# A change to a kernel

A Trainium2 kernel in raw Bass. Each change is traced through the code before it is run; then its result is given, and at the end why.

## The inputs

From the reference program:

~~~python
kernel_name = 'mk_seq_postln_d1_jaxref_r4_b46bf4'
~~~

The reference program's inputs, by name, type and shape:

~~~text
L0_attn_x: float32 [2, 2048, 256]
L0_attn_w_qkv: float32 [768, 256]
L0_attn_w_o: float32 [256, 256]
L0_attn_ln1_g: float32 [256]
L0_attn_ln1_b: float32 [256]
L0_attn_ln2_g: float32 [256]
L0_attn_ln2_b: float32 [256]
L0_attn_mlp_w1: float32 [1024, 256]
L0_attn_mlp_b1: float32 [1024]
L0_attn_mlp_w2: float32 [256, 1024]
L0_attn_mlp_b2: float32 [256]
L0_ffn_wqkv: float32 [2, 256, 1536]
L0_ffn_q_scale: float32 [2, 64]
L0_ffn_k_scale: float32 [2, 64]
L0_ffn_wo: float32 [2, 512, 256]
L0_ffn_ln_g: float32 [2, 256]
L0_ffn_ln_b: float32 [2, 256]
L0_ffn_w1: float32 [2, 256, 1364]
L0_ffn_b1: float32 [2, 1364]
L0_ffn_w2: float32 [2, 682, 256]
L0_ffn_b2: float32 [2, 256]
~~~

## The kernel

This version passes the check below. Parts that the changes do not touch are left out, as marked.

~~~python
from contextlib import ExitStack
import concourse.bass as bass
import numpy as np
from concourse import mybir
F32 = mybir.dt.float32
F32R = mybir.dt.float32r
I32 = mybir.dt.int32
ALU = mybir.AluOpType
ACT = mybir.ActivationFunctionType
AX = mybir.AxisListType
P = 128
B, SEQ, D = 2, 2048, 256
TOK = B * SEQ
NCH = TOK // P
U = 4
# ... lines 16 to 25 left out
BIG = 3.0e38
class Attention:
# ... lines 28 to 37 left out
        self.WCOLS = KD * self.QKV + self.KO * D
    def head(self, p, i):
        row, tiles = p % self.HPT, 2 * (p // self.HPT)
        return (tiles + i) * self.HPT + row
ATT_A = Attention(heads=16, dim=16, rows=32, row_step=32)
ATT_B = Attention(heads=8, dim=64, rows=64, row_step=64)
class Mlp:
    def __init__(self, hidden, gated, turns, z_banks, first_z_banks, early):
        self.H, self.gated = hidden, gated
        self.TURNS, self.Y = turns, turns[2:6]
        self.Z, self.FIRST_Z = z_banks, first_z_banks
        self.EARLY = early
        self.NF = -(-hidden // P)
        self.rows = [min(P, hidden - P * f) for f in range(self.NF)]
        self.FULL = hidden // P * P
        self.REST = hidden - self.FULL
        self.LAST = 64 + self.REST
        self.IN = 2 * self.FULL + self.LAST if gated else hidden
        self.WCOLS = KD * self.IN + self.NF * D
MLP_A = Mlp(4 * D, False, (0, 4, 5, 6, 7, 3), (1, 2), (0, 1), 4)
MLP_B = Mlp(int(D * 4 * 2 / 3), True, (0, 2, 6, 7, 1, 3), (4, 5), (0, 2), 2)
WA = max(ATT_A.WCOLS, ATT_B.WCOLS)
WM = max(MLP_A.WCOLS, MLP_B.WCOLS)
A_FIRST, A_LAST = -4, NCH + 2
def a_chunk(n):
    return 0 <= n < NCH
def a_batch_first(n):
    return n % (NCH // B) == 0
def a_keys(n):
    before, now = (n - 1) % 3, n % 3
    lo, hi = min(before, now), max(before, now)
    return slice(lo, hi + 1, hi - lo), (0 if now == lo else 1)
A_PIECES = (0, 1, 3, 4, 2, 5, 6, 7)
def a_round(i):
    return i // 4, i % 4
def a_heads_bank(n):
    return 7 if n == NCH - 1 else 1
def a_out_step(n, part):
    return 3 * n + 1 + part + {(NCH - 2, 2): 1, (NCH - 1, 0): -1}.get((n, part), 0)
def a_steps():
    return range(A_FIRST, A_LAST)
B_FIRST, B_LAST = -3, NCH + 2
def b_chunk(n):
    return 0 <= n < NCH
def b_batch_first(n):
    return n % (NCH // B) == 0
def b_out(n):
    return {NCH - 4: 1, NCH - 3: 6, NCH - 1: 5}.get(n, 4)
def b_projected(n, part):
    return [(1, 2, 5), (3, 4, 6)][n][part] if n < 2 else 3 * n + (2, 1, 3)[part]
def b_steps():
    return range(B_FIRST, B_LAST)
def build(nc, io):
    x_state = nc.dram_tensor("x_state", ((LAYERS + 1) * TOK, D), F32, kind="Internal").ap()
    x_state_sh = nc.dram_tensor("x_state_sh", ((LAYERS + 1) * (TOK + P), P), F32, kind="Internal").ap()
    x_mid = nc.dram_tensor("x_mid", (TOK, D), F32, kind="Internal").ap()
    x_mid_sh = nc.dram_tensor("x_mid_sh", (TOK + P, P), F32, kind="Internal").ap()
    inverse_rows = nc.dram_tensor("inverse_rows", (2 * 32, P), F32, kind="Internal").ap()
    ctx = ExitStack()
    with ctx:
        def sbuf(name, shape, dt=F32, at=ctx):
            return at.enter_context(nc.sbuf_tensor(name, shape, dt))
        def sem(name):
            return ctx.enter_context(nc.semaphore(name))
        psum = ctx.enter_context(nc.psum_tensor("psum", [P, 8, 512], F32))
        bank = [psum[:, i, :] for i in range(8)]
        work = bank[0:3]
        scores = bank[3:5]
        probs_t = bank[5:7]
        heads_out = bank[7]
# ... lines 108 to 141 left out
        head_t, a_o = rope_in[:, 2:4, :].rearrange("p a d -> p (a d)"), mask[:]
# ... lines 143 to 181 left out
        a_probs = sbuf("a_probs", [P, 2, 4, P], at=a_ctx)
# ... lines 183 to 211 left out
        SA = sems("a", """load0 load1 load2 load3 res0 res1 store0 store1 params phase_set
            ln_step ln_rstd z_ready xt_ready h32_ready h_hi h_lo
            projected v_copied qk_twice stack_t kt_hi kt_lo qt_rounded qt_ready
            scores_ready max_ready exp_ready pt_ready pt_copied select_ready pv_done head_copied
            out_steps o_ready o_hi o_lo y_ready""")
        SB = sems("b", """load0 load1 load2 load3 res0 res1 store0 store1 params
            xt_ready h_hi h_lo projected v_copied q_squared k_squared norm2_part norm2_ready rnorm_ready
            rope_ready q_parts k_parts q_rot k_rot qk_t kt_hi qt_hi kt_copied qt_copied
            scores_ready max_ready exp_ready pt_ready pt_act pt_dve pv_done
# ... lines 221 to 352 left out
        def sp_mlp(sp, c, S, layer, opening=False):
            def token_rows(ap, start, cols=slice(0, D), n=GT):
# ... lines 355 to 358 left out
            def load(t_local, slot):
# ... lines 360 to 365 left out
                sp.dma_start(halves[0], token_rows(x_mid, t_local * GT, slice(0, P))).then_inc(s, 16)
                sp.dma_start(halves[1], token_rows(x_mid_sh, t_local * GT, slice(0, P))).then_inc(s, 16)
                sp.dma_start(halves[2], token_rows(x_mid, t_local * GT, slice(P, D))).then_inc(s, 16)
            def store_sum(t_local, t):
                if c is MLP_B and layer + 1 < LAYERS:
                    sp.dma_start(token_rows(x_state, (layer + 1) * TOK + t_local * GT), g_new[:]).then_inc(S["store"], 16)
                    sp.dma_start(token_rows(x_state_sh, (layer + 1) * (TOK + P) + t_local * GT + 1, slice(0, P)),
                                 g_new[:, :, P:D]).then_inc(S["store"], 16)
            def store(t_local, t):
                sp.wait_ge(S["fin_ready"], fin(c, t) + 1)
                if c is MLP_A:
                    sp.dma_start(token_rows(x_state, t_local * GT), g_fin[:]).then_inc(S["store"], 16)
                    sp.dma_start(token_rows(x_state_sh, t_local * GT + 1, slice(0, P)), g_fin[:, :, P:D]).then_inc(S["store"], 16)
# ... lines 379 to 453 left out
        def a_out(n):
            return bank[3 if n < NCH - 3 else 2]
# ... lines 456 to 459 left out
        def pe_attention_a(pe):
            c, S = ATT_A, SA
            W0, W1, W2, O = bank[0], bank[1], bank[2], bank[3]
# ... lines 463 to 466 left out
            def transpose_z(m):
# ... lines 468 to 474 left out
                for k in range(KD):
                    mm = nc.tensor.transpose(W1[:, k * P:k * P + P], z[:, k * P:k * P + P], ident[:])
                mm.then_inc(S["xt_ready"], 1)
            def project(out, c0, w):
                for k in range(KD):
                    mm = product3(out[:, 0:w], h_hi[:, k * P:k * P + P], h_lo[:, k * P:k * P + P],
                                  wqkv_hi[:, k, c0:c0 + w], wqkv_lo[:, k, c0:c0 + w], k == 0, k == KD - 1)
                return mm
            def project_qk(n):
                if n == 0:
                    pe.wait_ge(wa_split, 4)
                pe.wait_ge(S["h_hi"], n + 1)
                pe.wait_ge(S["h_lo"], n + 1)
                if n > 0:
                    pe.wait_ge(S["kt_lo"], n)
                project(W0, 0, 512).then_inc(S["projected"], 1)
            def project_v(n):
                if n == 0:
                    pe.wait_ge(wa_split, 6)
                pe.wait_ge(S["qk_twice"], 2 * n + 2)
                project(W0, 512, 256).then_inc(S["projected"], 1)
            def transpose_tiles(out, twice):
                src = twice[:].rearrange("p h s d -> p (h s d)")
                for t in range(4):
                    mm = nc.tensor.transpose(out[:, t * P:t * P + P], src[:, t * P:t * P + P], ident[:])
                mm.then_inc(S["stack_t"], 1)
            def transpose_k(n):
                pe.wait_ge(S["v_copied"], n + 1)
                transpose_tiles(W0, k_twice)
            def transpose_q(n):
                pe.wait_ge(S["qk_twice"], 2 * n + 2)
                pe.wait_ge(S["h32_ready"], min(n + 2, NCH))
                if n > 0:
                    pe.wait_ge(S["qt_ready"], n)
                if n > 2:
                    pe.wait_ge(S["o_lo"], n - 2)
                transpose_tiles(W1, q_twice)
            def scores(n, p):
# ... lines 513 to 523 stand in the diff
                            out = bank[4 + g][:, j * 256:j * 256 + 256].rearrange("p (a k) -> p a k", a=2)
                            if a_batch_first(n):
                                mm = nc.tensor.matmul(out[:, now, :], q_t[rows, t, n % 2, :], k_t[part][rows, t, n % 3, :],
                                                      start=part == 0, stop=part == 1)
# ... lines 528 to 534 stand in the diff
                    pe.wait_ge(S["pt_copied"], i)
                for k in range(4):
                    mm = nc.tensor.transpose(W2[:, k * P:k * P + P], a_probs[:, i % 2, k, :], ident[:])
                mm.then_inc(S["pt_ready"], 1)
            def values(n, p):
                if n + p > 0:
                    pe.wait_ge(S["head_copied"], 2 * n + p)
                if p == 0:
                    pe.wait_ge(S["v_copied"], n + 1)
                    if a_chunk(n - 2):
                        pe.wait_ge(S["y_ready"], min(n - 1, NCH - 3))
                pe.wait_ge(S["select_ready"], 4 * n + 2 * p + 2)
                blocks = [(n, p_now)] if a_batch_first(n) else [(n - 1, p_before), (n, p_now)]
                for j in range(2):
                    t = 2 * p + j
# ... lines 550 to 556 stand in the diff
                pe.wait_ge(S["head_copied"], 2 * n + 2)
                pe.wait_ge(S["qt_ready"], min(n + 3, NCH))
                if 0 < n < NCH - 1:
                    pe.wait_ge(S["o_lo"], n)
                for r in range(4):
                    mm = nc.tensor.transpose(bank[a_heads_bank(n)][:, r * P:r * P + P], head_t[:, r * P:r * P + P], ident[:])
                mm.then_inc(S["out_steps"], 1)
            def transpose_o(n):
                pe.wait_ge(S["o_ready"], 2 * n + 2)
                if n == NCH - 3:
                    pe.wait_ge(MA["h32_ready"], KD)
                for k in range(KD):
                    mm = nc.tensor.transpose(bank[a_heads_bank(n)][:, D + k * P:D + k * P + P], a_o[:, k * P:k * P + P], ident[:])
                mm.then_inc(S["out_steps"], 1)
            def out_project(n):
                if n == 0:
                    pe.wait_ge(wa_split, SPLIT)
                pe.wait_ge(S["o_hi"], n + 1)
                pe.wait_ge(S["o_lo"], n + 1)
                if n < NCH - 3:
                    pe.wait_ge(S["head_copied"], 2 * n + 4)
                else:
                    pe.wait_ge(S["pt_copied"], 4 * NCH)
                if n > NCH - 3:
                    pe.wait_ge(S["y_ready"], n)
                for k in range(KD):
                    mm = product3(a_out(n)[:, 0:D], a_o_hi[:, k * P:k * P + P], a_o_lo[:, k * P:k * P + P],
                                  wo_hi[:, k, :], wo_lo[:, k, :], k == 0, k == KD - 1)
                mm.then_inc(S["out_steps"], 1)
            for s in a_steps():
                if s == NCH:
                    break
                if a_chunk(s):
                    scores(s, 0)
                if a_chunk(s - 1):
                    transpose_probs(4 * s - 1)
                if a_chunk(s - 2) and s < NCH - 1:
                    transpose_o(s - 2)
                if s == NCH - 1:
                    pe.wait_ge(S["kt_lo"], NCH)
                    pe.wait_ge(S["qt_ready"], NCH)
                    pe.wait_ge(S["o_ready"], 2 * (NCH - 3) + 2)
                    pe_mlp(pe, MLP_A, MA, None, opening="z")
                if s == -1:
                    project_qk(0)
                if a_chunk(s + 2):
                    transpose_z(s + 2)
                if a_chunk(s + 1) and s > -1:
                    project_qk(s + 1)
                if a_chunk(s):
                    transpose_probs(4 * s)
                if a_chunk(s - 1):
                    values(s - 1, 1)
                if a_chunk(s):
                    scores(s, 1)
                    transpose_probs(4 * s + 1)
                if a_chunk(s + 1):
                    project_v(s + 1)
                    transpose_q(s + 1)
                if s == NCH - 1:
                    transpose_o(NCH - 3)
                elif a_chunk(s - 2):
                    out_project(s - 2)
                if a_chunk(s + 1):
                    transpose_k(s + 1)
                if a_chunk(s):
                    transpose_probs(4 * s + 2)
                    values(s, 0)
                if a_chunk(s - 1) and s < NCH - 1:
                    transpose_heads(s - 1)
            transpose_probs(4 * NCH - 1)
            pe_mlp(pe, MLP_A, MA, None, opening=0)
            out_project(NCH - 3)
            transpose_heads(NCH - 2)
            values(NCH - 1, 1)
            transpose_o(NCH - 2)
            pe_mlp(pe, MLP_A, MA, None, opening=1)
            transpose_heads(NCH - 1)
            out_project(NCH - 2)
            pe_mlp(pe, MLP_A, MA, None, opening=2)
            transpose_o(NCH - 1)
            pe_mlp(pe, MLP_A, MA, None, opening=3)
            out_project(NCH - 1)
        def pe_attention(pe, layer, opening=False):
            c, S, g0 = ATT_B, SB, layer * NCH
            W0, W1, W2, O = bank[0], bank[2], bank[1], bank[3]
            mlp, behind = mlp_behind(layer)
            early = [bank[i] for i in mlp.Z]
            wqkv_hi = wa_hi[:, 0:KD * c.QKV].rearrange("p (k n) -> p k n", k=KD)
            wqkv_lo = wa_lo[:, 0:KD * c.QKV].rearrange("p (k n) -> p k n", k=KD)
            wo_hi = wa_hi[:, KD * c.QKV:c.WCOLS].rearrange("p (k n) -> p k n", k=c.KO)
            wo_lo = wa_lo[:, KD * c.QKV:c.WCOLS].rearrange("p (k n) -> p k n", k=c.KO)
            def transpose_x(n):
                pe.wait_ge(S[f"load{n % U}"], b_load_count(layer, n))
                if n == 2:
                    pe.wait_ge(S["v_copied"], g0 + 1)
                    if layer > 0:
                        pe.wait_ge(behind["y_added"], 4 * NGRP * layer - 1)
                if n == 3:
                    pe.wait_ge(S["h_lo"], g0 + 3)
                if n > 3:
                    pe.wait_ge(S["v_copied"], g0 + n - 1)
                src = x_in[:, n % U, :, :].rearrange("p a d -> p (a d)")
                out = early[0][:, n * D:n * D + D] if n < 2 else W2
                for k in range(KD):
                    mm = nc.tensor.transpose(out[:, k * P:k * P + P], src[:, k * P:k * P + P], ident[:])
                mm.then_inc(S["xt_ready"], 1)
            def project(n, part, out):
                for k in range(KD):
                    mm = product3(out[:], b_h_hi[:, n % 2, k * P:k * P + P], b_h_lo[:, n % 2, k * P:k * P + P],
                                  wqkv_hi[:, k, part * 512:part * 512 + 512], wqkv_lo[:, k, part * 512:part * 512 + 512],
                                  k == 0, k == KD - 1)
                mm.then_inc(S["projected"], 1)
# ... lines 670 to 686 left out
            def project_v(n):
# ... lines 688 to 693 left out
                project(n, 2, (early[0], O, W2)[min(n, 2)])
            def transpose_rotated(n, i):
# ... lines 696 to 698 left out
                for t in range(4):
                    mm = nc.tensor.transpose(out[:, t * P:t * P + P], rot[i][:, t * P:t * P + P], ident[:])
                mm.then_inc(S["qk_t"], 1)
            def scores(n, r):
# ... lines 703 to 711 left out
                pair, now = a_keys(n)
                at = n % 3 if b_batch_first(n) else pair
                for j in range(2):
                    t = 2 * r + j
                    outs = []
                    for b in range(2):
                        out = bank[4 + 2 * r + b][:, j * 256:j * 256 + 256].rearrange("p (a k) -> p a k", a=2)
                        outs.append(out[:, now, :] if b_batch_first(n) else out)
                    for q, k, first, last in ((q_t_hi, k_t_hi, True, False), (q_t_hi, k_t_lo, False, False),
                                              (q_t_lo, k_t_hi, False, True)):
                        for b in range(2):
                            rows = slice(64 * b, 64 * b + 64)
                            mm = nc.tensor.matmul(outs[b], q[rows, t, :], k[rows, t, at, :], start=first, stop=last)
                mm.then_inc(S["scores_ready"], 1)
            def transpose_probs(n, r):
                i = 2 * (g0 + n) + r
                pe.wait_ge(S["exp_ready"], i + 1)
                if n == NCH - 1 and r == 1:
                    pe.wait_ge(S["y_ready"], g0 + NCH - 2)
                now = a_keys(n)[1]
                for k in range(4):
                    for half in (now,) if b_batch_first(n) else (0, 1):
                        at = (k % 2) * 256 + half * P
                        mm = nc.tensor.transpose(bank[4 + 2 * r + k // 2][:, at:at + P], b_probs[:, r, k, half, :], ident[:])
                mm.then_inc(S["pt_ready"], 1)
            def values(n, r):
                i = 2 * (g0 + n) + r
                pe.wait_ge(S["pt_act"], i + 1)
                pe.wait_ge(S["pt_dve"], i + 1)
                if r == 0:
                    pe.wait_ge(S["v_copied"], g0 + max(n + 1, 2))
                    if n > 0:
                        pe.wait_ge(S["o_scaled"], g0 + n)
                now = a_keys(n)[1]
                blocks = [(n, now)] if b_batch_first(n) else [(n - 1, 1 - now), (n, now)]
                for j in range(2):
                    t = 2 * r + j
                    for m, half in blocks:
                        for b in range(2):
                            rows, h = slice(64 * b, 64 * b + 64), 2 * t + b
                            mm = nc.tensor.matmul(O[rows, t * P:t * P + P], v_tok[m % U][:, h * 64:h * 64 + 64],
                                                  b_pt[:, r, 2 * j + b, half, :], start=(m == blocks[0][0]), stop=(m == n),
                                                  tile_position=(0, 64 * b))
                mm.then_inc(S["pv_done"], 1)
            def out_project(n):
# ... lines 757 to 766 left out
                for k in range(c.KO):
                    mm = product3(bank[b_out(n)][:, 0:D], b_o_hi[:, k * P:k * P + P], b_o_lo[:, k * P:k * P + P],
                                  wo_hi[:, k, :], wo_lo[:, k, :], k == 0, k == c.KO - 1)
                mm.then_inc(S["wo_ready"], 1)
# ... lines 771 to 782 left out
            for s in b_steps():
# ... lines 784 to 786 left out
                if b_chunk(s - 1):
                    values(s - 1, 0)
                    values(s - 1, 1)
# ... lines 790 to 827 left out
        def hidden_bank(c, f, part=0):
            return bank[c.TURNS[(2 * f + part if c.gated else f) % 6]]
        def z_bank(c, t, k):
            return bank[(c.FIRST_Z if t % NGRP == 0 else c.Z)[k]]
        B_LOWS = [("u_lo_dve", 1), ("u_lo_pool", 1), ("u_lo_dve", 2), ("u_lo_pool", 2), ("u_lo_pool", 3), ("u_lo_dve", 3)]
        def pe_mlp(pe, c, S, layer, opening=None):
# ... lines 834 to 837 left out
            y_banks = [[bank[i] for i in c.Y[0:2]], [bank[i] for i in c.Y[2:4]]]
            def transpose_z(t, banks):
                pe.wait_ge(S["z_ready"], t + 1)
                for k in range(KD):
                    for i in range(4):
                        mm = nc.tensor.transpose(bank[banks[k]][:, i * P:i * P + P], g_z[:, i, k * P:k * P + P], ident[:])
                mm.then_inc(S["xt_ready"], 1)
            def hidden(t, f, steady):
# ... lines 846 to 857 left out
                for out, c0, w in targets:
                    for k in range(KD):
                        mm = product3(out[0:w, :], w1_hi[:, k, c0:c0 + w], w1_lo[:, k, c0:c0 + w],
                                      g_h_hi[:, k, :], g_h_lo[:, k, :], k == 0, k == KD - 1)
                    mm.then_inc(S["in_ready"], 1)
            def down(t, half):
# ... lines 864 to 868 left out
                for f in range(c.NF):
# ... lines 870 to 877 left out
                    for i in range(2):
                        ch = 2 * half + i
                        at, y = slice(ch * P, ch * P + P), y_banks[half][i][:, 0:D]
                        if r == P:
                            mm = product3(y, u_hi[:, f, at], u_lo[:, f, at], w2_hi[:, f, :], w2_lo[:, f, :], f == 0, f == c.NF - 1)
                        else:
                            nc.tensor.matmul(y, u_hi[0:c.LAST, f, at], w2_hi[0:c.LAST, f, :], start=False, stop=False)
                            mm = nc.tensor.matmul(y, u_hi[0:c.LAST, f, at], w2_lo[0:c.LAST, f, :], start=False, stop=True)
                mm.then_inc(S["y_ready"], 1)
# ... lines 887 to 932 left out
        def piece(cols, i):
            w = -(-cols // SPLIT)
            return slice(i * w, min(cols, i * w + w))
        def split_low(eng, engine, raw, lo, hi, hi_done, done, cols, i, before, turn=None):
# ... lines 937 to 939 left out
        def dve_attention_a(v):
            c, S = ATT_A, SA
            W0, W1, W2 = bank[0], bank[1], bank[2]
# ... lines 943 to 953 left out
                nc.vector.tensor_scalar_add(var_eps[:], mean_var[:, 1:2], EPS).then_inc(S["ln_step"], 1)
            def normalize(m):
                v.wait_ge(S["ln_rstd"], m + 1)
                if m > 0:
                    v.wait_ge(S["xt_ready"], m)
                nc.vector.tensor_scalar(z[:], x_of(m), mean_var[:, 0:1], rstd[:], ALU.subtract,
                                        ALU.mult).then_inc(S["z_ready"], 1)
            def gain_bias(m):
                if m == 0:
                    v.wait_ge(consts_loaded, 32)
                v.wait_ge(S["xt_ready"], m + 1)
                if m > 0:
                    v.wait_ge(S["h_lo"], m)
                if a_chunk(m - 4):
                    v.wait_ge(S["o_hi"], m - 3)
                for k in range(KD):
                    ins = nc.vector.tensor_scalar(h32[:, k * P:k * P + P], W1[:, k * P:k * P + P],
                                                  vec_a[:, k:k + 1], vec_a[:, 2 + k:3 + k], ALU.mult, ALU.add)
                ins.then_inc(S["h32_ready"], 1)
            def low_k_t(n):
                v.wait_ge(S["kt_hi"], n + 1)
                now = n % 3
                nc.vector.tensor_tensor(k_t[1][:, :, now, :], W0[:].rearrange("p (t q) -> p t q", q=P),
                                        k_t[0][:, :, now, :].bitcast(F32), ALU.subtract).then_inc(S["kt_lo"], 1)
            def finish_q_t(n):
                v.wait_ge(S["qt_rounded"], n + 1)
                if n == 0:
                    v.wait_ge(S["params"], 32)
                if n >= 2:
                    v.wait_ge(S["scores_ready"], 4 * (n - 2) + 4)
                nc.vector.scalar_tensor_tensor(q_t[:, :, n % 2, :], W1[:].rearrange("p (t q) -> p t q", q=P), row_kind[:, 0:1],
# ... lines 985 to 991 stand in the diff
                    v.wait_ge(consts_set, 1)
                v.wait_ge(S["scores_ready"], i + 1)
                data = big[:].unsqueeze(2).to_broadcast([P, 4, P]) if a_batch_first(n) else s[:, :, 1 - now, :]
                nc.vector.copy_predicated(s[:, :, now, :], picks, data).then_inc(S["max_ready"], 1)
                v.wait_ge(S["max_ready"], 2 * i + 1)
                nc.vector.tensor_reduce(a_neg_max[:, n % 2, r, :], s[:, :, now, :], AX.X, ALU.min).then_inc(S["max_ready"], 1)
            def normalize_heads(n):
                v.wait_ge(S["out_steps"], a_out_step(n, 0))
                src = bank[a_heads_bank(n)].rearrange("p (h d) -> p h d", d=32)
                nc.vector.reciprocal(a_inv[:], src[:, :, 16]).then_inc(S["o_ready"], 1)
                v.wait_ge(S["o_ready"], 2 * n + 1)
                nc.vector.tensor_tensor(heads(a_o), src[:, :, 0:16], a_inv[:].unsqueeze(2).to_broadcast([P, 16, 16]),
                                        ALU.mult).then_inc(S["o_ready"], 1)
            def split_o(n):
                v.wait_ge(S["o_hi"], n + 1)
                nc.vector.tensor_tensor(a_o_lo, bank[a_heads_bank(n)][:, D:2 * D], a_o_hi.bitcast(F32), ALU.subtract).then_inc(S["o_lo"], 1)
            def add_residual(n):
                v.wait_ge(S["out_steps"], a_out_step(n, 2))
                v.wait_ge(S[f"res{n % 2}"], 16 * (n // 2 + 1))
                v.wait_ge(S[f"store{n % 2}"], 16 + 16 * (n // 2))
                nc.vector.tensor_tensor(y_out[:, n % 2, :], a_out(n)[:, 0:D], x_res[:, n % 2, :], ALU.add).then_inc(S["y_ready"], 1)
            for s in a_steps():
                if s == NCH:
                    add_residual(NCH - 3)
                if a_chunk(s - 2) and s != NCH + 1:
                    normalize_heads(s - 2)
                if a_chunk(s):
                    maxima(4 * s)
                    maxima(4 * s + 1)
                if a_chunk(s + 2):
                    gain_bias(s + 2)
# ... lines 1023 to 1053 left out
        def dve_attention(v, layer, opening=False):
            c, S, g0 = ATT_B, SB, layer * NCH
            W0, W1, W2, O = bank[0], bank[2], bank[1], bank[3]
# ... lines 1057 to 1097 left out
            def maxima(n, r):
# ... lines 1099 to 1101 left out
                v.wait_ge(S["scores_ready"], i + 1)
                if i >= 2:
                    v.wait_ge(S["exp_ready"], i - 1)
                now = a_keys(n)[1]
                at = slice(now * P, now * P + P) if b_batch_first(n) else slice(0, 2 * P)
                for k in range(4):
                    out = masked[:, r, k, :, :].rearrange("p a q -> p (a q)")
                    src = bank[4 + 2 * r + k % 2][:, (k // 2) * 256:(k // 2) * 256 + 256]
                    ins = nc.vector.tensor_tensor_reduce(out[:, at], src[:, at], (mask if now else mask0)[:, at], -1.0, BIG,
                                                         ALU.add, ALU.min, neg_max[:, r, k:k + 1])
                ins.then_inc(S["max_ready"], 1)
            def copy_probs(n, r):
                i = 2 * (g0 + n) + r
                v.wait_ge(S["pt_ready"], i + 1)
                if i >= 2:
                    v.wait_ge(S["pv_done"], i - 1)
                b_copy_probs(nc.vector.tensor_copy, n, r, 1).then_inc(S["pt_dve"], 1)
            def invert_sums(n):
                v.wait_ge(S["exp_ready"], 2 * (g0 + n) + 2)
# ... lines 1121 to 1125 left out
            def scale_o(n):
                v.wait_ge(S[f"inv_spread{n % 2}"], 32 * ((g0 + n) // 2) + 32)
                v.wait_ge(S["pv_done"], 2 * (g0 + n) + 2)
# ... lines 1129 to 1132 left out
                nc.vector.tensor_tensor(b_o[:].rearrange("p (t q) -> p t q", q=P), O[:].rearrange("p (t q) -> p t q", q=P),
                                        b_inv_t[:, n % 2, :, :], ALU.mult).then_inc(S["o_scaled"], 1)
            def add_residual(n):
# ... lines 1136 to 1138 left out
                nc.vector.tensor_tensor(y_out[:, n % 2, :], bank[b_out(n)][:, 0:D], x_res[:, n % 2, :], ALU.add).then_inc(S["y_ready"], 1)
            if opening == 1:
                v.wait_ge(S["h_hi"], g0 + 2)
                nc.vector.tensor_tensor(b_h_lo[:].rearrange("p n d -> p (n d)"), bank[mlp_behind(layer)[0].Z[0]][:],
# ... lines 1143 to 1210 left out
        def b_copy_probs(copy, n, r, pair):
            src = bank[4 + 2 * r + pair].rearrange("p (k a q) -> p k a q", k=2, a=2)
            dst = b_pt[:, r, 2 * pair:2 * pair + 2, :, :]
            if b_batch_first(n):
                now = a_keys(n)[1]
                return copy(dst[:, :, now, :], src[:, :, now, :])
# ... lines 1217 to 1230 left out
        def dve_mlp(v, c, S, layer, opening=None):
# ... lines 1232 to 1235 left out
            def norm_stats(t, slot):
                v.wait_ge(S[f"load{slot}"], m_load_count(c, t, slot))
                for i in range(4):
                    ins = nc.vector.bn_stats(g_stats[:, i, :], ln_in(slot, i))
                ins.then_inc(S["stats"], 1)
                v.wait_ge(S["stats"], t + 1)
                for i in range(4):
                    ins = nc.vector.bn_aggr(g_mv[:, i, :], g_stats[:, i, :])
                ins.then_inc(S["aggr"], 1)
                v.wait_ge(S["aggr"], t + 1)
                nc.vector.tensor_scalar_add(g_ve[:], g_mv[:, :, 1], EPS).then_inc(S["var"], 1)
            def normalize(t, slot):
                v.wait_ge(S["rstd"], t + 1)
                for i in range(4):
                    ins = nc.vector.tensor_scalar(g_z[:, i, :], ln_in(slot, i), g_mv[:, i, 0:1],
                                                  g_rstd[:, i:i + 1], ALU.subtract, ALU.mult)
                ins.then_inc(S["z_ready"], 1)
# ... lines 1253 to 1281 left out
            def add_product(t, slot, half):
# ... lines 1283 to 1287 left out
                for i in range(2 * half, 2 * half + 2):
                    y = bank[c.Y[i]]
                    nc.vector.tensor_tensor(g_new[:, i, :], y[:, 0:D], g_sum[slot][:, i, :],
                                            ALU.add).then_inc(S["y_added"], 1)
            def add_old(t, slot, at=slice(0, 4)):
# ... lines 1293 to 1296 left out
            def finish_stats(t, slot, at=slice(0, 4), more=0):
                t = fin(c, t)
                v.wait_ge(S["f_sum"], t + 1 + more)
                for i in range(at.start, at.stop):
                    ins = nc.vector.bn_stats(f_stats[:, i, :], g_sum[slot][:, i, :])
                ins.then_inc(S["f_stats"], 1)
                v.wait_ge(S["f_stats"], t * 2 + 1 + 2 * more)
                for i in range(at.start, at.stop):
                    ins = nc.vector.bn_aggr(f_mv[:, i, :], f_stats[:, i, :])
                ins.then_inc(S["f_stats"], 1)
                v.wait_ge(S["f_stats"], t * 2 + 2 + 2 * more)
                nc.vector.tensor_scalar_add(f_ve[:, at], f_mv[:, at, 1], EPS).then_inc(S["f_var"], 1)
            def finish(t, slot, at=slice(0, 4), more=0):
# ... lines 1310 to 1316 left out
                for i in range(at.start, at.stop):
                    ins = nc.vector.tensor_scalar(g_fin[:, i, :], g_sum[slot][:, i, :], f_mv[:, i, 0:1],
                                                  f_rstd[:, i:i + 1], ALU.subtract, ALU.mult)
                ins.then_inc(S["fin_ready"], 1)
            def group(t, slot, more, steady=True):
# ... lines 1322 to 1352 left out
                if not more and next_layer(layer) >= LAYERS:
                    add_old(t, slot, slice(0, 2))
                    finish_stats(t, slot, slice(0, 2))
                    finish(t, slot, slice(0, 2))
                    add_product(t, slot, 1)
                    add_old(t, slot, slice(2, 4))
                    finish_stats(t, slot, slice(2, 4), 1)
                    finish(t, slot, slice(2, 4), 1)
# ... lines 1361 to 1397 left out
        def split_high(a, raw, hi, loaded, hi_done, cols, i, before):
            a.wait_ge(loaded, before * 16 + 16)
            at = piece(cols, i)
            nc.scalar.activation(hi[:, at], raw[:, at], ACT.Copy).then_inc(hi_done, 1)
        def act_attention_a(a):
            c, S = ATT_A, SA
            W0, W1, W2, O = bank[0], bank[1], bank[2], bank[3]
            def h_high(m):
# ... lines 1406 to 1408 left out
                nc.scalar.activation(h_hi, h32[:], ACT.Copy).then_inc(S["h_hi"], 1)
            def copy_twice(n, i):
                a.wait_ge(S["projected"], 2 * n + 1)
                if n > 0:
                    a.wait_ge(S["stack_t"], 2 * n)
                src = W0[:, i * 256:i * 256 + 256].rearrange("p (h d) -> p h d", d=c.DH)
                nc.scalar.activation((q_twice, k_twice)[i][:], src.unsqueeze(2).to_broadcast([P, c.NH, 2, c.DH]), ACT.Copy,
                                     scale=(-c.DH ** -0.5, 1.0)[i]).then_inc(S["qk_twice"], 1)
            def copy_v(n):
                a.wait_ge(S["projected"], 2 * n + 2)
                if n >= VRING:
                    a.wait_ge(S["pv_done"], 2 * (n - VRING + 1) + 2)
                if n == 0:
                    a.wait_ge(S["phase_set"], 1)
                nc.scalar.activation(v_aug[:, n % VRING, :, 0:16], W0[:, 0:256].rearrange("p (h d) -> p h d", d=16),
                                     ACT.Copy).then_inc(S["v_copied"], 1)
            def round_k_t(n):
                a.wait_ge(S["stack_t"], 2 * n + 2)
                if n >= 3:
                    a.wait_ge(S["scores_ready"], 4 * (n - 2) + 4)
                nc.scalar.activation(k_t[0][:, :, n % 3, :], W0[:].rearrange("p (t q) -> p t q", q=P),
                                     ACT.Copy).then_inc(S["kt_hi"], 1)
            def round_q_t(n):
                a.wait_ge(S["stack_t"], 2 * n + 1)
                if n == 0:
                    a.wait_ge(S["params"], 32)
                else:
                    a.wait_ge(S["qt_ready"], n)
                nc.scalar.activation(q_rounded[:].rearrange("p t q -> p (t q)"), W1[:], ACT.Copy,
                                     scale=row_kind[:, 1:2]).then_inc(S["qt_rounded"], 1)
            def exponentials(i):
                n, r = a_round(i)
                a.wait_ge(S["max_ready"], 2 * i + 2)
                if i >= 2:
# ... lines 1443 to 1451 stand in the diff
                n, r = a_round(i)
                a.wait_ge(S["pt_ready"], i + 1)
                if n > 0:
                    a.wait_ge(S["pv_done"], 2 * (n - 1) + r // 2 + 1)
                nc.scalar.activation(p_now[:, r, :, :].rearrange("p h q -> p (h q)"), W2[:], ACT.Copy).then_inc(S["pt_copied"], 1)
            def copy_heads(n, p):
                a.wait_ge(S["pv_done"], 2 * n + p + 1)
                if n > 0:
                    a.wait_ge(S["out_steps"], 3 * n - 2)
                at = slice(p * D, p * D + D)
                nc.scalar.activation(head_t[:, at], O[:, at], ACT.Copy).then_inc(S["head_copied"], 1)
            def o_high(n):
                a.wait_ge(S["out_steps"], a_out_step(n, 1))
                a.wait_ge(S["xt_ready"], min(n + 5, NCH))
                nc.scalar.activation(a_o_hi, bank[a_heads_bank(n)][:, D:2 * D], ACT.Copy).then_inc(S["o_hi"], 1)
            for s in a_steps():
                if a_chunk(s - 1):
                    if s < NCH:
                        copy_heads(s - 1, 0)
                    copy_probs(4 * s - 1)
                    if s == NCH:
                        act_mlp(a, MLP_A, MA, None, opening="gate")
                        copy_heads(s - 1, 0)
                        copy_heads(s - 1, 1)
                if a_chunk(s - 2) and s != NCH - 1:
                    o_high(s - 2)
                if a_chunk(s):
                    exponentials(4 * s)
                if a_chunk(s + 1):
                    copy_twice(s + 1, 1)
                if a_chunk(s):
                    exponentials(4 * s + 1)
                    copy_probs(4 * s)
                if a_chunk(s + 1):
                    copy_twice(s + 1, 0)
                if s == NCH - 1:
                    act_mlp(a, MLP_A, MA, None, opening="h")
                if a_chunk(s - 1) and s < NCH:
                    copy_heads(s - 1, 1)
                if a_chunk(s):
                    copy_probs(4 * s + 1)
                if a_chunk(s + 1):
                    copy_v(s + 1)
                if a_chunk(s):
                    exponentials(4 * s + 2)
                if a_chunk(s + 1):
                    round_q_t(s + 1)
                    round_k_t(s + 1)
                if s == NCH - 1:
                    o_high(NCH - 3)
                if a_chunk(s):
                    exponentials(4 * s + 3)
                    copy_probs(4 * s + 2)
                if a_chunk(s + 2) and s < 0:
                    h_high(s + 2)
                if s + 2 == 0:
                    for i in A_PIECES:
                        split_high(a, w_raw, wa_hi, wa_loaded, wa_hi_done, c.WCOLS, i, 0)
                if 4 <= s < 4 + SPLIT:
                    split_high(a, wm_raw, wm_hi, wm_loaded, wm_hi_done, MLP_A.WCOLS, s - 4, 0)
        def act_attention(a, layer, opening=False):
            c, S, g0 = ATT_B, SB, layer * NCH
            W0, W1, W2 = bank[0], bank[2], bank[1]
            early = [bank[i] for i in mlp_behind(layer)[0].Z]
            def h_high(n):
                a.wait_ge(S["xt_ready"], g0 + n + 1)
                a.wait_ge(S["projected"], 3 * g0 + b_projected(n - 2, 2))
                nc.scalar.activation(b_h_hi[:, n % 2, :], W2[:, 0:D], ACT.Copy).then_inc(S["h_hi"], 1)
            def copy_qk(n, i):
                parts, squared = (("q_parts", "q_squared"), ("k_parts", "k_squared"))[i]
                a.wait_ge(S["projected"], 3 * g0 + b_projected(n, i))
                if g0 + n >= 2:
                    a.wait_ge(S[parts], 4 * (g0 + n - 1))
                src = (W0, W1)[i] if n else early[i]
                nc.scalar.activation(qk[i][:, n % 2, :], src[:], ACT.Copy)
                nc.scalar.activation(squares[i][:, n % 2, :], src[:], ACT.Square).then_inc(S[squared], 1)
            def copy_v(n):
                a.wait_ge(S["projected"], 3 * g0 + b_projected(n, 2))
                if n >= U:
                    a.wait_ge(S["pv_done"], 2 * (g0 + n - U + 1) + 2)
                nc.scalar.activation(v_tok[n % U][:], (early[0], bank[3], W2)[min(n, 2)][:], ACT.Copy).then_inc(S["v_copied"], 1)
            def k_t_high(n):
                a.wait_ge(S["qk_t"], 2 * (g0 + n) + 1)
                if n >= 3:
                    a.wait_ge(S["scores_ready"], 2 * (g0 + n - 2) + 2)
                nc.scalar.activation(k_t_hi[:, :, n % 3, :], W1[:].rearrange("p (t q) -> p t q", q=P), ACT.Copy).then_inc(
                    S["kt_hi"], 1)
            def q_t_high(n):
                a.wait_ge(S["qk_t"], 2 * (g0 + n) + 2)
                if n >= 1:
                    a.wait_ge(S["scores_ready"], 2 * (g0 + n - 1) + 2)
                nc.scalar.activation(q_t_hi[:], W0[:].rearrange("p (t q) -> p t q", q=P), ACT.Copy).then_inc(S["qt_hi"], 1)
            def exponentials(n, r):
# ... lines 1545 to 1548 left out
                now = a_keys(n)[1]
                for k in range(4):
                    out, src = [x[:, r, k, now, :] if b_batch_first(n) else x[:, r, k, :, :].rearrange("p a q -> p (a q)")
                                for x in (b_probs, masked)]
                    ins = nc.scalar.activation(out, src, ACT.Exp, bias=neg_max[:, r, k:k + 1], scale=-1.0,
                                               accum_out=row_sum[:, n % 2, 4 * r + k:4 * r + k + 1])
                ins.then_inc(S["exp_ready"], 1)
            def copy_probs(n, r):
                i = 2 * (g0 + n) + r
                a.wait_ge(S["pt_ready"], i + 1)
                if i >= 2:
                    a.wait_ge(S["pv_done"], i - 1)
                b_copy_probs(lambda out, src: nc.scalar.activation(out, src, ACT.Copy), n, r, 0).then_inc(S["pt_act"], 1)
            def o_high(n):
# ... lines 1563 to 1565 left out
                nc.scalar.activation(b_o_hi[:], b_o[:], ACT.Copy).then_inc(S["o_hi"], 1)
            if opening == 1:
                a.wait_ge(S["xt_ready"], g0 + 2)
                nc.scalar.activation(b_h_hi[:].rearrange("p n d -> p (n d)"), early[0][:], ACT.Copy).then_inc(S["h_hi"], 2)
                return
            if opening == 2:
# ... lines 1572 to 1579 left out
                nc.scalar.activation(warm[:], minus_half[:, 0:1], ACT.Exp)
# ... lines 1581 to 1612 left out
        def act_mlp(a, c, S, layer, opening=False):
            vec, b0 = (vec_a, 8) if c is MLP_A else (vec_b, 10)
            def h_high(t):
                a.wait_ge(S["h32_ready"], t * KD + KD)
                nc.scalar.activation(g_h_hi[:], g_h32[:], ACT.Copy).then_inc(S["h_hi"], 1)
            def gates(t, f):
# ... lines 1619 to 1627 left out
                rows = slice(0, P) if r == P else slice(64, 64 + r)
                nc.scalar.activation(gate[f % RING][0:r, :], hidden_bank(c, f)[rows, :], ACT.Gelu,
                                     bias=vec[rows, b0 + f:b0 + f + 1]).then_inc(S["gate_ready"], 1)
            def high(t, f):
# ... lines 1632 to 1634 left out
                nc.scalar.activation(u_hi[0:r, f, :], src[f % RING][0:r, :], ACT.Copy).then_inc(S["u_hi"], 1)
# ... lines 1636 to 1670 left out
        def pool_attention_a(pool):
# ... lines 1672 to 1684 left out
            def select(i):
                r = i % 4
                pool.wait_ge(S["pt_copied"], i + 1)
                now, before = p_now[:, r, :, :], p_before[:, r, :, :]
                if not a_batch_first(i // 4):
                    nc.gpsimd.affine_select(before, now, [[0, 4], [-1, P]], ALU.is_ge, 0.0, base=-1, channel_multiplier=1)
                nc.gpsimd.affine_select(now, now, [[0, 4], [1, P]], ALU.is_ge, 0.0, base=0, channel_multiplier=-1).then_inc(
# ... lines 1692 to 1778 left out
        def pool_mlp(pool, c, S, layer, opening=None):
# ... lines 1780 to 1786 left out
            def residual(t, slot, steady):
# ... lines 1788 to 1794 left out
                for i in range(2):
                    half = slice(i * P, i * P + P)
                    ins = nc.gpsimd.tensor_tensor(g_sum[slot][:, :, half], src[:, :, i, :],
                                                  row_b2[:, half].unsqueeze(1).to_broadcast([P, 4, P]), ALU.add)
                ins.then_inc(S["res_ready"], 1)
# ... lines 1800 to 1803 left out
            def inverse_std_behind(t, at=slice(0, 4), more=0):
# ... lines 1805 to 1844 left out
            if next_layer(layer) >= LAYERS:
                inverse_std_behind(base + (NGRP - 1), slice(0, 2))
                inverse_std_behind(base + (NGRP - 1), slice(2, 4), 1)
# ... lines 1848 to 1854 left out
def contraction_tiles(w):
    tile = P
    k, n = w.shape
    tiles = -(-k // tile)
    out = np.zeros((P, tiles, n), np.float32)
    for i in range(tiles):
        part = w[i * tile:(i + 1) * tile]
        out[:part.shape[0], i] = part
    return out.reshape(P, tiles * n)
# ... lines 1864 to 1947 left out
~~~

## The check

Each version is built for the chip and then run in the instruction-level simulator with its race detector on. The run must end, and the outputs must be finite and agree with the reference within bounds. A version can fail by a data race, a semaphore race, a deadlock, NaN or inf, wrong values, a read of memory that it has not written, or a refusal by the build. The simulator fills memory that was never written with NaN and refuses most reads of bytes that still belong to an earlier tile.

## Change 1, to the kernel above

~~~diff
--- before.py
+++ after.py
@@ -513,11 +513,11 @@
                 if p == 0:
                     pe.wait_ge(S["kt_lo"], n + 1)
                     pe.wait_ge(S["qt_ready"], n + 1)
-                if n + p > 0:
-                    pe.wait_ge(S["exp_ready"], 4 * n + 2 * p)
                 pair, now = a_keys(n)
                 for j in range(2):
                     t = 2 * p + j
+                    if n + p > 0:
+                        pe.wait_ge(S["exp_ready"], 4 * n + t - 1)
                     for part in range(2):
                         for g in range(4):
                             rows = slice(32 * g, 32 * g + 32)
@@ -528,7 +528,7 @@
                             else:
                                 mm = nc.tensor.matmul(out, q_t[rows, t, n % 2, :], k_t[part][rows, t, pair, :],
                                                       start=part == 0, stop=part == 1)
-                mm.then_inc(S["scores_ready"], 2)
+                    mm.then_inc(S["scores_ready"], 1)
             def transpose_probs(i):
                 pe.wait_ge(S["exp_ready"], i + 1)
                 if i > 0:
@@ -550,7 +550,7 @@
                     for m, probs_of in blocks:
                         for g in range(4):
                             mm = nc.tensor.matmul(O[32 * g:32 * g + 32, t * P:t * P + P], v_aug[:, m % VRING, 4 * t + g, :],
-                                                  probs_of[:, 2 * p + g // 2, 2 * (g % 2) + j, :],
+                                                  probs_of[:, t, g, :],
                                                   start=(m == blocks[0][0]), stop=(m == n), tile_position=(0, 32 * g))
                 mm.then_inc(S["pv_done"], 1)
             def transpose_heads(n):
@@ -985,7 +985,7 @@
                                                q_rounded[:].bitcast(F32), ALU.mult, ALU.subtract).then_inc(S["qt_ready"], 1)
             def maxima(i):
                 n, r = a_round(i)
-                s = psum[:, 4 + 2 * (i % 2):6 + 2 * (i % 2), :].rearrange("p b (j a k) -> p (b j) a k", j=2, a=2)
+                s = psum[:, 4:8, 256 * (i % 2):256 * (i % 2) + 256].rearrange("p g (a k) -> p g a k", a=2)
                 now = a_keys(n)[1]
                 if i == 0:
                     v.wait_ge(S["params"], 32)
@@ -1443,9 +1443,8 @@
                     a.wait_ge(S["pt_ready"], i - 1)
                 now = a_keys(n)[1]
                 for k in range(4):
-                    b, j = k // 2, k % 2
-                    at = j * 256 + now * P
-                    ins = nc.scalar.activation(a_probs[:, i % 2, k, :], bank[4 + 2 * (i % 2) + b][:, at:at + P], ACT.Exp,
+                    at = (i % 2) * 256 + now * P
+                    ins = nc.scalar.activation(a_probs[:, i % 2, k, :], bank[4 + k][:, at:at + P], ACT.Exp,
                                                bias=a_neg_max[:, n % 2, r, k:k + 1], scale=-1.0)
                 ins.then_inc(S["exp_ready"], 1)
             def copy_probs(i):
~~~

### Trace

1. The hunks in order.
 - Hunk 1 (`scores`): one PE wait `exp_ready >= 4n+2p` per pair becomes one wait per `t`, `4n+t-1`.
 - Hunk 2: `scores_ready` gets +1 after each `t` in place of +2 after two.
 - Hunk 3 (`values`): the moving operand becomes `probs_of[:, t, g, :]`.
 - Hunk 4 (`maxima`): DVE view `s` covers banks 4 to 7, columns 256*(i%2) to +256, in place of two whole banks.
 - Hunk 5 (`exponentials`): ACT reads `bank[4 + k]` at `(i % 2) * 256 + now * P`.

2. Which scores does a round now hold? PE writes `bank[4 + g][:, j * 256:j * 256 + 256]` for t = 2p+j. Round i = 4n+t has i%2 = j. Its four entries k are the four g, in banks 4, 5, 6, 7 at half j. DVE's `s` has shape [P, 4, 2, 128], so `s[:, :, now, :]` is [P, 4, 128], four groups 512 elements apart. The old view gave four groups 256 apart, also [P, 4, 128]. The shape against `big[:]...to_broadcast([P, 4, P])` is unchanged, and one PSUM operand stays within a legal pattern. The ACT column for an odd i with now=1 is 256+128=384 up to 512, inside the bank.

3. Do head indices agree through `values`? Round r puts k=g in `a_probs[:, i % 2, k, :]`, `transpose_probs` writes W2 column block k, and `copy_probs` stores it in `p_now[:, r, k]`. `values` for p=1, j=0, g=3 reads `[:, 2, 3, :]` with `v_aug` slice 4*2+3 = 11. The scores came from q_t rows 96:128, tile 2. Same head. Under the old order, k = 2*(g%2)+j in round 2p+g//2 named that head, so both mappings are closed. `select_ready >= 4n+2p+2` covers rounds 2p and 2p+1, exactly those now read. `pv_done >= 2(n-1)+r//2+1` guards rounds 0,1 by p=0 and rounds 2,3 by p=1, which matches t//2 = p.

4. Semaphore counts. Each chunk adds four to `scores_ready`, as before, all from PE matmuls, which complete in program order. Chunk 0: after t=0 the value is 1, after t=1 it is 2, then 3 and 4. `round_k_t` and `finish_q_t` wait for 4(n-2)+4, a full chunk, so they are untouched. No second incrementer appears.

5. Can the new waits hang? Chunk 0: t=0,1 have no wait, since n+p=0; t=2 needs exp 1, t=3 needs exp 2. Chunk 5: t=0 needs 19, t=1 needs 20, t=2 needs 21, t=3 needs 22. Last chunk NCH-1=31: 123 to 126. The old pair wait was 4n+2p, so t=1 of p=0 asks for 20, the same as the old maximum; all others in pair 0 ask for less. For p=1, t=3 asks for 22, again the old value. `exponentials(4n-1)` needs `pt_ready >= 4n-2`, and PE has issued `transpose_probs(4s + 2)` of the previous chunk before this point. No new cycle.

6. Do bytes get overwritten too early? Round 20 writes half 0, last used by round 18; exp 19 means rounds 0 to 18 have finished. Round 21 writes half 1, last used by round 19; exp 20 covers it. Round 22 waits for 21, covering round 20. The bytes are ordered for ACT. DVE's use precedes ACT's through `max_ready >= 2i+2`. At byte level this closes.

7. Accumulation bits: does the `start=part == 0` matmul on half 1 clear the bits of a group still open on half 0? For each t, part 0 and part 1 of all four g are issued before the next t. Group t=0 is complete when t=1 starts, and clearing bits leaves data. The four row tiles g go to four different banks. Closed.

8. Same bank, different engines, is the remaining question. The Trainium skill's PSUM page says that two engines on one bank × 32-partition quadrant collide even at disjoint columns, reads against reads included, and that guarding must be by bank, not by address. Trace chunk 0:
 - PE writes t=0 into half 0 of banks 4 to 7, then `mm.then_inc(S["scores_ready"], 1)`.
 - PE goes directly to t=1, no wait (n+p=0), and writes half 1 of banks 4 to 7 on all 128 partitions.
 - DVE `maxima(0)` waits for `scores_ready >= 1`, then runs `copy_predicated` into `s[:, :, now, :]`, which is half 0 of the same banks 4 to 7.
 Nothing orders the t=1 matmuls with that DVE write. The params and consts waits of i==0 may delay DVE on the first trip, so a later one is needed.

9. Middle trip, n=5. t=1 waits for exp 20, which is likely already met once t=0 has passed on 19 and the last exp finishes. `maxima(20)` waits only for `scores_ready >= 21`, which t=0 supplies. The t=1 matmuls of banks 4 to 7 can run beside DVE's access to those banks. Likewise t=0 passes on exp 19 while `exponentials(19)` may still be reading banks 4 to 7, half 1.

10. DVE against ACT. `maxima(4 * s)` and `maxima(4 * s + 1)` follow each other. `maxima(1)` waits for `scores_ready >= 2`, with no wait on `exp_ready`. `exponentials(0)` starts at `max_ready >= 2`, the end of `maxima(0)`. So DVE writes and reads half 1 of banks 4 to 7 while ACT reads half 0 of banks 4, 5, 6, 7. In the version before, round 0 lay in banks 4,5 and round 1 in banks 6,7, so this pair was disjoint by bank. The old +2 after both t also kept PE out of those banks until both rounds could begin. Both separations are gone.

11. Does some other printed wait close it? `a.wait_ge(S["pt_ready"], i - 1)` in `exponentials` concerns `a_probs` reuse. `max_ready` orders ACT after the matching maxima only, not the next maxima after ACT. Neither closes the pairs of steps 8 to 10.

12. Other users of banks 4 to 7: the MLP's hidden banks start in `pe_mlp(..., opening=0)` after `transpose_probs(4 * NCH - 1)`, which waits for exp 128, all rounds. The inner waits of `hidden` are left out, but this order on the PE queue already covers the scores. Nothing new there.

13. Weighing: the mapping, counts and byte reuse all hold, so wrong values and hang are unlikely. The fault is that consecutive rounds now share all four banks among PE, DVE and ACT with order only by column half. DVE `maxima(i+1)` beside ACT `exponentials(i)` has no ordering edge on any round pair inside a chunk, so the forecast is a data race in the form of a PSUM bank conflict. The remaining doubt is whether the detector judges by bank or by bytes alone.

Verdict before the run: it fails with a data race (chance of passing: 10 in 100).

### Result

The version failed with a data race.

~~~text
PsumBankConflict: PSUM bank conflict (core 0): DVE WRITE(psum) and the earlier PE WRITE(psum) both use PSUM bank 4, partitions 0-31, and nothing orders them: the earlier instruction is PE instruction #37 and engine DVE is only synchronized with PE instructions through #32.
Prior Instruction I-1453 :  PE Matmult out=[dt.float32@psum_set+2304:[[4096, 128], [1, 128]]] in=[dt.float32r@k_t_low_set+384:[[1536, 32], [1, 128]], dt.float32r@q_t_set+256:[[1024, 32], [1, 128]]] start_tensor_calc=False stop_tensor_calc=True tile_size=(32, 128) tile_position=(0, 0) 
Current Instruction I-15907 : DVE CopyPredicated wait:S[a_scores_ready]>=1 out=[dt.float32@psum_set+2048:[[4096, 128], [512, 4], [1, 128]]] in=[dt.int32@not_yet_set:[[128, 128], [0, 4], [1, 128]], dt.float32@big_set:[[1, 128], [0, 4], [0, 128]]]  update:S[a_max_ready]++1
~~~

## Trying a fix

Step 8 found it; step 10 names the DVE/ACT pair. `psum_set+2304` is the t=1 Matmult in bank 4, `psum_set+2048` is `maxima(0)`'s CopyPredicated, released by `a_scores_ready>=1`. The repair tried here returns alternate rounds to separate bank pairs and orders row tiles that then share a bank.

~~~diff
--- before.py
+++ after.py
@@ -214,5 +214,5 @@
             projected v_copied qk_twice stack_t kt_hi kt_lo qt_rounded qt_ready
             scores_ready max_ready exp_ready pt_ready pt_copied select_ready pv_done head_copied
-            out_steps o_ready o_hi o_lo y_ready""")
+            out_steps o_ready o_hi o_lo y_ready row_turn""")
         SB = sems("b", """load0 load1 load2 load3 res0 res1 store0 store1 params
             xt_ready h_hi h_lo projected v_copied q_squared k_squared norm2_part norm2_ready rnorm_ready
@@ -519,8 +519,10 @@
                     if n + p > 0:
                         pe.wait_ge(S["exp_ready"], 4 * n + t - 1)
-                    for part in range(2):
-                        for g in range(4):
+                    for turn, part in ((0, 0), (0, 1), (1, 0), (1, 1)):
+                        if turn == 1 and part == 0:
+                            pe.wait_ge(S["row_turn"], 4 * n + t + 1)
+                        for g in (turn, turn + 2):
                             rows = slice(32 * g, 32 * g + 32)
-                            out = bank[4 + g][:, j * 256:j * 256 + 256].rearrange("p (a k) -> p a k", a=2)
+                            out = bank[4 + 2 * j + g // 2][:, turn * 256:turn * 256 + 256].rearrange("p (a k) -> p a k", a=2)
                             if a_batch_first(n):
                                 mm = nc.tensor.matmul(out[:, now, :], q_t[rows, t, n % 2, :], k_t[part][rows, t, n % 3, :],
@@ -529,5 +531,6 @@
                                 mm = nc.tensor.matmul(out, q_t[rows, t, n % 2, :], k_t[part][rows, t, pair, :],
                                                       start=part == 0, stop=part == 1)
-                    mm.then_inc(S["scores_ready"], 1)
+                        if part == 1:
+                            mm.then_inc(S[("row_turn", "scores_ready")[turn]], 1)
             def transpose_probs(i):
                 pe.wait_ge(S["exp_ready"], i + 1)
@@ -986,5 +989,5 @@
             def maxima(i):
                 n, r = a_round(i)
-                s = psum[:, 4:8, 256 * (i % 2):256 * (i % 2) + 256].rearrange("p g (a k) -> p g a k", a=2)
+                s = psum[:, 4 + 2 * (i % 2):6 + 2 * (i % 2), :].rearrange("p b (j a k) -> p (b j) a k", j=2, a=2)
                 now = a_keys(n)[1]
                 if i == 0:
@@ -1444,6 +1447,6 @@
                 now = a_keys(n)[1]
                 for k in range(4):
-                    at = (i % 2) * 256 + now * P
-                    ins = nc.scalar.activation(a_probs[:, i % 2, k, :], bank[4 + k][:, at:at + P], ACT.Exp,
+                    at = (k % 2) * 256 + now * P
+                    ins = nc.scalar.activation(a_probs[:, i % 2, k, :], bank[4 + 2 * (i % 2) + k // 2][:, at:at + P], ACT.Exp,
                                                bias=a_neg_max[:, n % 2, r, k:k + 1], scale=-1.0)
                 ins.then_inc(S["exp_ready"], 1)
~~~

Even rounds use banks 4 and 5, odd rounds 6 and 7, so `exp_ready >= 4n+t-1` covers the last user of each pair. Entry k stays head g, and each t still signals once on `scores_ready`. Row tiles 0 and 2 finish before 1 and 3 enter their banks, by `row_turn`, which only PE raises and awaits, so no cycle forms. The new risks are one more semaphore and a left-out user of banks 4 to 7. Both look small. Chance of passing: 88 in 100.

The patched version passed the check.

The pass confirms the patched version as a whole. It was not run on a chip. It cures the fault: consecutive rounds use separate bank pairs, and each tile still signals `scores_ready` and waits on `exp_ready` separately. It gives up one round spread over four banks, and with it the overlap of all four row tiles of one round, since `row_turn` lets only two of a round's row tiles run at a time. No run tested that wait alone.

## Why change 1 failed

The deciding rule comes from the Trainium skill's PSUM page: a bank within a 32-partition quadrant is the unit, and disjoint columns do not separate engines.

Before the change, `scores_ready` rose by 2 only after both tiles, and each of the two rounds then had two banks of its own. DVE therefore started after PE had written the pair, and `maxima(i + 1)` could run beside `exponentials(i)` in other banks. PE came back to them only on `exp_ready >= 4n+2p`.

A chip could be harmed too: where the two accesses overlap in time, the PSUM page reports `PSUM_COLLISION`, wrong reads and mostly dropped writes.

The trace in hindsight. The forecast was right. Step 8 decided it and names the reported pair.
- Step 8, "so a later one is needed", is false. The message reports the first trip, `CopyPredicated` waiting on `a_scores_ready` at 1. The params and consts waits may delay DVE, but they order nothing against the tile 1 matmuls.
- Step 10, "kept PE out of those banks until both rounds could begin", is false. The +2 held DVE back until both tiles were written; `exp_ready >= 4n+2p` held PE back.

Step 12 is incomplete: `a_heads_bank` also gives bank 7 to `transpose_heads(NCH - 1)`, which PE likewise issues after `transpose_probs(4 * NCH - 1)`. Where the hidden banks start rests on the left-out lines of `pe_mlp`.

The result settles step 13's doubt: the detector judges by bank. The DVE against ACT pair of step 10 was not reported, and no run shown isolates it; the patched version keeps those rounds in separate banks.

Step 7 holds for change 1 because each row tile has its own bank. The patched version puts two row tiles in one bank, which is why it needs the `row_turn` wait.

To carry over. When a change regroups PSUM columns so that consecutive rounds share banks, or signals a multi-tile write earlier, check every pair of engines per bank and 32-partition quadrant, not per column range. If an edit puts two row tiles of one tiling mode into one bank and 32-partition quadrant, order those as well.
